# A change to a kernel

A Trainium2 kernel in raw Bass. Each change is traced through the code before it is run; then its result is given, and at the end why.

## The inputs

The reference program's inputs, by name, type and shape:

~~~text
x: float32 [6250, 256]
src: int32 [100000]
dst: int32 [100000]
L0_gnn_W: float32 [512, 256]
L0_gnn_b: float32 [256]
L0_mix_t: float32 [4]
L0_mix_w_qkv: float32 [256, 384]
L0_mix_mem_kv: float32 [2, 4, 32, 4]
L0_mix_w_out: float32 [128, 256]
L0_mix_b_out: float32 [256]
L0_mix_g_out: float32 [256]
L0_mix_g_pre: float32 [256]
L0_ffn_Wr: float32 [256, 8]
L0_ffn_br: float32 [8]
L0_ffn_ln_g: float32 [8, 256]
L0_ffn_ln_b: float32 [8, 256]
L0_ffn_W1: float32 [8, 256, 1024]
L0_ffn_b1: float32 [8, 1024]
L0_ffn_W2: float32 [8, 1024, 256]
L0_ffn_b2: float32 [8, 256]
~~~

## The kernel

This version passes the check below. Parts that the changes do not touch are left out, as marked.

~~~python
from contextlib import ExitStack
import concourse.bass as bass
from concourse import mybir
F32 = mybir.dt.float32
BF16 = mybir.dt.bfloat16
F32R = mybir.dt.float32r
I32 = mybir.dt.int32
U32 = mybir.dt.uint32
ALU = mybir.AluOpType
ACT = mybir.ActivationFunctionType
AX = mybir.AxisListType.X
ds = bass.ds
P = 128
N = 6250
D = 256
DC = D // P
NT = (N + P - 1) // P
# ... lines 18 to 20 left out
EFULL, EREST = EDGES // P, EDGES % P
EJ, EP = 7, EROWS // 7
NOWHERE = 1 << 20
STEPS_J = 7
STEP_BLOCK = 8
S_GROUP = 4
BLOCKS = (EFULL + 1 + (NT - 1) + STEP_BLOCK - 1) // STEP_BLOCK
# ... lines 28 to 32 left out
ACCW = D + 2
HEADS, HD = 4, 32
HID = HEADS * HD
MEM = 4
SPLITS = 4
KVW = 2 * HID + 2
EXPERTS, HIDDEN = 8, 1024
HC = HIDDEN // P
MT = 2 * P
# ... lines 42 to 54 left out
    def after(self, ins):
        self.count = self.count + 1
        ins.then_inc(self.sem, 1)
        self.eng.wait_ge(self.sem, self.count)
def until(eng, sem, value):
    if isinstance(value, int) and value <= 0:
        return
    eng.wait_ge(sem, value)
def stand_alone(eng, passed):
    eng.sem_inc(passed, 1)
def repeat(eng, links, body, first, end):
    start = links.count if links else 0
    body(first)
    if end - first <= 1:
        return
    per = (links.count - start) if links else 0
    with eng.Fori(first + 1, end) as i:
        if links:
            links.count = start + (i - first) * per if per else start
# ... lines 74 to 79 stand in the diff
def build_program(nc, x, src, dst, gnn_W, gnn_b, w_qkv, mem_kv, w_out, b_out, g_out, g_pre,
                  Wr, br, ln_g, ln_b, W1, b1, W2, b2, out):
    ctx = ExitStack()
    with ctx:
# ... lines 84 to 91 left out
        def dram(name, shape, dt=F32):
            return nc.dram_tensor(name, shape, dt, kind="Internal").ap()
# ... lines 94 to 96 left out
        s_d = dram("s_d", (NT, P, D))
# ... lines 98 to 108 left out
        def lend(stage, n):
            at = taken[stage]
            taken[stage] += n
            if stage != "a":
                assert at + n <= EXPERTS * HC * D - LATE
                return w2s[:, LATE + at:LATE + at + n]
            if at + n <= LATE:
                return w2s[:, at:at + n]
            at = max(at, LATE)
            taken[stage] = at + n
            at += NT * KVW - LATE
            assert at + n <= EXPERTS * DC * HIDDEN
            return w1s[:, at:at + n]
# ... lines 122 to 133 left out
        w_outs = lend("a", D)
# ... lines 135 to 145 left out
        ek = zs_flat[:, 0:8 * HID].rearrange("p (t d) -> p t d", t=8)
        kmax, kmaxb, kmaxrow, ctxs, ctxT = (xn_flat[:, k * HID:(k + 1) * HID] for k in range(5))
# ... lines 148 to 151 left out
        G = sb("G", [P, STEP_BLOCK, ACCW])
        S, S_r = shared("S", [P, 2, S_GROUP, P])
        S_flat = S[:, :, :, :].rearrange("p a b n -> p (a b n)")
        GW = STEP_BLOCK * ACCW
        G_half = [G, ring[:, 0:GW].rearrange("p (k w) -> p k w", w=ACCW)]
        S_half = [S, ring[:, GW:GW + 2 * S_GROUP * P].rearrange("p (a b n) -> p a b n", a=2, b=S_GROUP)]
# ... lines 158 to 171 left out
        ident = sb("ident", [P, P])
        iota = sb("iota", [P, P])
        before = sb("before", [P, P], BF16)
# ... lines 175 to 177 left out
        r16 = sb("r16", [P, NT])
# ... lines 179 to 183 left out
        cnt = sb("cnt", [P, EXPERTS], BF16)
        used = [0]
        def tiny(n):
# ... lines 187 to 193 stand in the diff
        u_s = lend("b", D)
        bacc = lend("b", HIDDEN)
        bres = lend("b", D)
        b2s = lend("b", D)
        w_qu = lend("b", DC * (HID + D)).rearrange("p (c n) -> p c n", c=DC)
        bg_bc, bo_bc, go_bc, M2, sB = (lend("b", D) for _ in range(5))
        drow_flat = lend("b", P * STEPS_J)[0:1, :]
        acc_at = drow_flat.bitcast(I32)
        cmpb = lend("b", 14 * 32).bitcast(BF16).rearrange("p (j d) -> p j d", j=14)
        sqj = lend("b", D)
        bsplit = lend("b", D // 2).bitcast(BF16)
# ... lines 205 to 208 left out
        ub_low, ub_a, ub_b, ub_acc = ub(w2s[:, 0:2 * RT * D]), ub(lend("c", 2 * RT * D)), ub(lend("c", 2 * RT * D)), ub(acc_flat)
# ... lines 210 to 221 left out
        xe = [inacc(2 * PAYW).rearrange("p (j w) -> p j w", w=PAYW) for _ in range(2)]
        xhi, xlo = ([inacc(DC * MT, acc_r_flat) for _ in range(2)] for _ in range(2))
        w1hi, w1lo = (inacc(DC * HIDDEN, acc_r_flat).rearrange("p (k n) -> p k n", n=HIDDEN) for _ in range(2))
        w1_end = moe_at[0]
        hhi, hlo = (inacc(HC * MT, acc_r_flat) for _ in range(2))
        b1c = [inacc(HC) for _ in range(2)]
        wid = [inacc(4).rearrange("p (j k) -> p j k", k=2) for _ in range(2)]
        nid = [inacc(2).bitcast(I32) for _ in range(2)]
# ... lines 230 to 264 left out
        qm = tiny2(HEADS)
        qsum = tiny2(HEADS)
        rq = tiny2(HEADS)
# ... lines 268 to 281 left out
        rn, nrm, ss6, ratio, nbias, dl, e2, w1, w2 = (tiny3(RT) for _ in range(9))
        ve, sd, rsd = (tiny3(RT, 2) for _ in range(3))
        st6, lg, mx, ix = tiny3(RT, 6), tiny3(RT, 8), tiny3(RT, 8), tiny3(RT, 8)
        mv, ixf, posf = tiny3(RT, 2), tiny3(RT, 2), tiny3(RT, 2)
        posi = [tiny3(RT, 2).bitcast(I32) for _ in range(2)]
# ... lines 287 to 293 left out
        bank = [ctx.enter_context(nc.psum_tensor(f"bank{i}", [P, 512], F32)) for i in range(8)]
        names = """consts_pool consts_dve weights_in neigh_in dve_links act_links sort_links edges_written edges_in
# ... lines 296 to 298 left out
            s_built p_ready acc_done waits_passed
            xa_in kv_mm kv_act kv_dve kmaxT km_ready kmaxrowT kmaxrow_ready mk_exp ek_sub ek_exp ctx_mm
            ctx_ready ctxT_mm ctxT_ready M2_mm M2_ready
            xb_in sb_in qu_mm qu_evac q_sub q_exp q_ready qT_mm qT_sb o_mm o_evac o_nrm bu_ready bu_out u_out
            w1_in w2raw_in w2_split w2_out bf_mm bf_evac fold_done b1_mm late_free w2_in
# ... lines 304 to 308 left out
        pair = {n: [sem(f"{n}{h}") for h in range(2)] for n in (
            "x_in", "var_ready", "ln_sd", "xn_ready", "s_ready", "xnT_mm", "xnT_ready", "z_mm", "z_ready", "z_out", "xnT_out", "s_out",
            "u_in", "b_in", "x1_out", "scattered",
# ... lines 312 to 317 stand in the diff
        W1_FREE = [g for g in range(GROUPS) if GROUP_AT[g] * PAYW < w1_end][-1]
        def part(it, half):
            return 2 * it + half if it else 1
# ... lines 321 to 323 left out
        s_t = s_d.rearrange("t p d -> p t d")
        bu_t = bu_d.rearrange("t p d -> p t d")
        out_t = out.rearrange("(t p) d -> p t d", p=P)
        def moe_tiles(eng, links, body):
            def two(turn):
                body(2 * turn, 0)
                body(2 * turn + 1, 1)
# ... lines 331 to 342 left out
        def load_w2(eng, first, end, done):
            for e in range(first, end):
                eng.dma_start(w2s_r[:, e * HC * D:(e + 1) * HC * D].bitcast(F32R), w2hi_d[e]).then_inc(done, 16)
        def split(eng, links, hi, lo, v):
            links.after(eng.tensor_copy(hi.bitcast(F32R), v))
            return eng.tensor_tensor(lo.bitcast(F32R), v, hi, ALU.subtract)
        SPLIT_AT = EXPERTS + 1
        SPLIT_END = SPLIT_AT + EXPERTS * SPLITS
        block = ctx.enter_context(nc.Block())
        @block.sync
        def _(sp):
            def load_x(i):
                for h in range(2):
                    until(sp, pair["x_in"][h], 16 * i)
# ... lines 357 to 373 left out
            def stores(i, first=False):
                store_unit(i, 0, 6 * i, 3)
                if not first:
# ... lines 377 to 387 left out
            def load_a(t):
                until(sp, s["kv_mm"], t)
# ... lines 390 to 392 left out
            sp.wait_ge(s["kv_mm"], NT)
            sp.dma_start(xTs[:, :], xnT_d[0]).then_inc(s["xb_in"], 16)
            sp.dma_start(sB[:, :], s_d[0]).then_inc(s["sb_in"], 16)
            def store_b(t):
                sp.wait_ge(s["bu_ready"], t + 1)
                sp.dma_start(bu_d[ds(t, 1), :, 0:D].rearrange("o p d -> (o p) d"), b_s).then_inc(s["bu_out"], 16)
            def io_b(t, first=False, last=False):
                if not last:
                    sp.wait_ge(s["qu_mm"], t + 1)
                    sp.dma_start(xTs[:, :], xnT_d[ds(t + 1, 1)].rearrange("o p d -> (o p) d")).then_inc(s["xb_in"], 16)
                sp.wait_ge(s["qu_evac"], t + 1)
                sp.dma_start(bu_d[ds(t, 1), :, D:2 * D].rearrange("o p d -> (o p) d"), u_s).then_inc(s["u_out"], 16)
                if not first:
                    store_b(t - 1)
                    sp.dma_start(sB[:, :], s_d[ds(t, 1)].rearrange("o p d -> (o p) d")).then_inc(s["sb_in"], 16)
            def io_load(t, to, frm):
                io_b(t)
                sp.dma_start(to, frm).then_inc(s["w1_in"], 16)
            def w1_of(e):
                return (w1s[:, ds(e * (DC * HIDDEN), DC * HIDDEN)].rearrange("p (c n) -> p c n", c=DC),
                        W1[ds(e, 1)].rearrange("o (c p) n -> p (o c) n", p=P))
            def store_split(e, q, n):
                sp.wait_ge(s["w2_split"], n + 1)
                for to, frm in ((w2hi_d, w2hi), (w2lo_d, w2lo)):
                    sp.dma_start(to[ds(e, 1), :, q * QW:(q + 1) * QW].rearrange("o p n -> (o p) n"), frm).then_inc(s["w2_out"], 16)
            def io_split(t, q):
                io_b(t)
                n = t - SPLIT_AT
                e = n - q * EXPERTS
                if e > 0:
                    store_split(e - 1, q, n - 1)
                elif q > 0:
                    store_split(EXPERTS - 1, q - 1, n - 1)
                sp.dma_start(w2raw.rearrange("p (c n) -> p c n", n=D),
                             w2_parts[ds(e, 1), q].rearrange("o p c n -> p (o c) n")).then_inc(s["w2raw_in"], 16)
            io_b(0, first=True)
            sp.wait_ge(s["M2_ready"], 1)
            for t in range(1, SPLIT_AT):
                io_load(t, *w1_of(t - 1))
            for t in range(SPLIT_AT, SPLIT_END):
                io_split(t, (t - SPLIT_AT) // EXPERTS)
            io_b(SPLIT_END)
# ... lines 435 to 440 left out
                sp.dma_start(b, bu_t[:, t0:t0 + nt, 0:D]).then_inc(pair["b_in"][g % 2], 16)
            load_ub(0)
            load_ub(1)
            for t in range(SPLIT_END + 1, NT - 1):
                io_b(t)
            io_b(NT - 1, last=True)
            store_b(NT - 1)
            sp.wait_ge(s["u_out"], 16 * NT)
            sp.wait_ge(s["bu_out"], 16 * NT)
            load_ub(2)
            load_ub(3)
            for g in range(GROUPS):
# ... lines 453 to 475 left out
            def load_xe(t, h, turn):
                r = sp.value_load(moetab[0:1, ds(t, 1)], min_val=0, max_val=PADROW)
                until(sp, s["xe_free"], t - 1)
                sp.dma_start(xe[h], bucket_d[ds(r, MT), :].rearrange("(j p) w -> p j w", p=P)).then_inc(pair["xe_in"][h], 16)
            def load_xes(turn):
                for h in range(2):
                    load_xe(2 * turn + h, h, turn)
# ... lines 483 to 485 left out
        def _(pool):
            def iota_f(ap, pattern, base, mult):
                return pool.iota(ap, pattern=pattern, base=base, channel_multiplier=mult, allow_small_or_imprecise_dtypes=True)
# ... lines 489 to 498 left out
            def add_unit(i, h, t0, nt):
                pool.wait_ge(pair["xn_ready"][h], i + 1)
                until(pool, pair["s_out"][h], 16 * i)
                pool.tensor_tensor(ss[h][:, 0:nt, :], x_all[:, ds(t0, nt), :], xn[h][:, 0:nt, :], ALU.add).then_inc(pair["s_ready"][h], 1)
# ... lines 503 to 536 left out
            for step in range(STEP_BLOCK * BLOCKS):
                half, k = step // STEP_BLOCK % 2, step % STEP_BLOCK
# ... lines 539 to 541 left out
                pool.indirect_dma_start(out=G_half[half][:, k, 0:D], out_offset=None, in_=z_d[:, :],
                                        in_offset=bass.IndirectOffsetOnAxis(ap=srcT[:, step:step + 1], axis=0)
                                        ).then_inc(g_in[half][k // S_GROUP], 16)
# ... lines 545 to 572 left out
            def add_y(t, par, j):
# ... lines 574 to 576 left out
                pool.indirect_dma_start(out=out[:, :], out_offset=bass.IndirectOffsetOnAxis(ap=nid[par][:, j:j + 1], axis=0),
                                        in_=ys[par][:, j, :], in_offset=None, compute_op=ALU.add).then_inc(s["y_add"], 16)
# ... lines 579 to 591 left out
        def _(act):
# ... lines 593 to 630 left out
            for to, frm in ((w_qu[:, :, HID:HID + D], gnn_W[0:D, :].rearrange("(c p) n -> p c n", p=P)),
# ... lines 632 to 642 left out
                act.dma_start(to, frm).then_inc(s["weights_in"], 16)
                n_w += 1
            with nc.allow_non_contiguous_dma(reason="small parameters, transposed once"):
# ... lines 646 to 651 left out
                act.dma_start(mv1[:, 0:HID], mem_kv[1].rearrange("h d m -> m (h d)")).then_inc(s["weights_in"], 16)
            assert n_w + 3 * DC + 2 == N_WEIGHTS
            act.wait_ge(s["unsorted_ready"], 2)
            with act.If(act.value_load(flag[0:1, 0:1], min_val=0, max_val=1) > 0):
                act.dma_start(kept_d, edges_d).then_inc(s["edges_kept"], 16)
                act.wait_ge(s["edges_kept"], 16)
                def feed(row):
                    until(act, s["row_out"], 32 * row)
# ... lines 660 to 670 left out
            act.activation(r16[:, :], t49, ACT.Sqrt).then_inc(s["sd_ready"], 1)
            def kv(t):
                act.wait_ge(s["kv_mm"], t + 1)
                act.activation(kv_all[:, ds(t, 1), 0:2 * HID].rearrange("p o w -> p (o w)"), bank[4][:, 0:2 * HID], ACT.Copy,
                               scale=r16[:, ds(t, 1)]).then_inc(s["kv_act"], 1)
# ... lines 676 to 679 left out
            act.activation(mkT[:, :], mkT[:, :], ACT.Exp).then_inc(s["mk_exp"], 1)
            def exp_k(g, nt=8, rows=P):
                act.wait_ge(s["ek_sub"], g + 1)
                act.activation(ek[0:rows, 0:nt, :], ek[0:rows, 0:nt, :], ACT.Exp).then_inc(s["ek_exp"], 1)
            for g in range(6):
                exp_k(g)
# ... lines 686 to 692 stand in the diff
                act.activation(nrmB, ssB, ACT.Sqrt).then_inc(s["o_nrm"], 1)
            def copy_qT(t):
                act.wait_ge(s["qT_mm"], t + 1)
# ... lines 696 to 716 stand in the diff
                    act.wait_ge(s["y_ready"], part(g, first // 3))
                    y = acc[:, t0 + first:t0 + min(first + 3, nt), 0:D]
                    a = act.activation(y, y, ACT.Relu)
# ... lines 720 to 737 left out
            def r_xT(g):
                nt = GROUP_LEN[g]
                until(act, s["lg_mm"], g)
                for half in range((nt + 2) // 3):
                    act.wait_ge(s["xT_mm"], part(g, half))
                    left = min(nt - 3 * half, 3)
                    if left > 2:
                        act.activation(xT6[:, 3 * half + 2, :], bank[2 * half + 1][:, 0:D], ACT.Copy)
                    n = min(left, 2)
                    act.activation(xT6[:, 3 * half:3 * half + n, :], bank[2 * half][:, 0:n * D].rearrange("p (t d) -> p t d", d=D),
                                   ACT.Copy).then_inc(s["xT_ready"], 1)
            def r_e2(g):
                nt = GROUP_LEN[g]
                act.wait_ge(s["pick_ready"], g + 1)
                act.activation(e2[:, 0:nt], dl[:, 0:nt], ACT.Exp).then_inc(s["e2_ready"], 1)
# ... lines 753 to 795 left out
        def _(dve):
# ... lines 797 to 812 left out
            dve.tensor_scalar(ident[:, :], iota[:, :], pcol, None, ALU.is_equal).then_inc(s["consts_dve"], 1)
# ... lines 814 to 817 left out
            def stats(i, h, t0, nt):
# ... lines 819 to 828 left out
                dve.tensor_scalar(mean_rstd[:, 1, ds(t0, nt)], mv6[:, 0:nt, 1], EPS_LN, None, ALU.add).then_inc(pair["var_ready"][h], 1)
# ... lines 830 to 874 left out
            def sort_edges():
# ... lines 876 to 894 left out
                def sort_row(row):
# ... lines 896 to 909 left out
                    dve.tensor_scalar(at_i[:, 1:2], pos_f, float(P), None, ALU.add).then_inc(s["row_pos"], 1)
# ... lines 911 to 917 left out
            def tables():
# ... lines 919 to 939 left out
                dve.tensor_scalar(d128, dcol, float(P), None, ALU.mult).then_inc(s["ecol_ready"], 1)
# ... lines 941 to 949 left out
            dve.tensor_scalar(go_bc[:, :], go_bc[:, :], float(D) ** 0.5, None, ALU.mult).then_inc(s["consts_dve"], 1)
# ... lines 951 to 957 left out
            for j in range(STEPS_J):
                a = dve.tensor_scalar(steps_f[:, j, 1, :], steps_e[:, j, 1, :], d128[:, j:j + 1], None, ALU.subtract)
            a.then_inc(s["stepsf_ready"], 1)
            z_unit(UN - 1, 1, 3)
            for k, tab in ((0, srcT), (1, dstT)):
                to = tab[:, :].rearrange("e (p j) -> e j p", j=STEPS_J)
                for half, (j0, j1) in enumerate(((0, 4), (4, 7))):
                    dve.wait_ge(s["stepT_ready"], 2 * k + half + 1)
                    a = dve.tensor_copy(to[:, j0:j1, :], bank[2 * k + half][:, 0:(j1 - j0) * P].rearrange("e (j p) -> e j p", p=P))
# ... lines 967 to 969 left out
            L.after(dve.tensor_tensor(t49, var49, rstd, ALU.mult))
            L.after(dve.tensor_tensor(t49, t49, rstd, ALU.mult))
            dve.tensor_scalar(t49, t49, float(D), None, ALU.mult).then_inc(s["rstd_ready"], 1)
            dve.wait_ge(s["sd_ready"], 1)
            L.after(dve.tensor_scalar(r16[:, :], r16[:, :], TINY, None, ALU.max))
            L.after(dve.reciprocal(r16[:, :], r16[:, :]))
            dve.tensor_scalar(r16[:, :], r16[:, :], float(D) ** 0.5, None, ALU.mult).then_inc(s["rstd_ready"], 1)
# ... lines 977 to 982 left out
            dve.memset(G_half[1][:, :, D:ACCW], 1.0)
            dve.memset(kmax, -3e38)
            dve.memset(kv_all[:, :, 2 * HID:KVW], 1.0).then_inc(s["consts_dve"], 1)
            dve.wait_ge(s["drow_in"], 16)
            L.after(dve.tensor_scalar(acc_at, drow_flat, float(PAYW), None, ALU.mult))
            def build_S(group, half, slot):
                dve.tensor_tensor(S_half[half][:, slot, :, :], iota[:, :].rearrange("p (o n) -> p o n", o=1).to_broadcast([P, S_GROUP, P]),
                                  dstT[:, ds(S_GROUP * group, S_GROUP)].rearrange("p (g o) -> p g o", o=1).to_broadcast([P, S_GROUP, P]),
                                  ALU.is_equal).then_inc(s["s_built"], 1)
            def walk(i, half, hooks={}):
                _, places = nc.values_load_multi_w_load_instructions(
                    acc_at[0:1, ds(STEP_BLOCK * i, STEP_BLOCK)], engines=[mybir.EngineType.DVE], min_val=0, max_val=NT * PAYW,
                    skip_runtime_bounds_check_because="a count of at most NT tiles, times the width of one")
                for k in range(STEP_BLOCK):
                    step = STEP_BLOCK * i + k
                    if k % S_GROUP == 0:
                        until(dve, s["p_ready"], step - S_GROUP)
                        build_S(2 * i + k // S_GROUP + 2, 1 - half, k // S_GROUP)
# ... lines 1001 to 1007 stand in the diff
            build_S(1, 0, 1)
            L.after(dve.tensor_copy(bres[0:EXPERTS, :], b2s[0:EXPERTS, :]))
            for k in range(3):
                to = brows[32 * k:32 * k + EXPERTS, :]
                L.after(dve.tensor_copy(brows[0:EXPERTS, :] if k == 0 else bsplit[0:EXPERTS, :], bres[0:EXPERTS, :]))
                part_k = brows[0:EXPERTS, :] if k == 0 else bsplit[0:EXPERTS, :]
                if k:
                    dve.tensor_copy(to, part_k)
                if k < 2:
                    L.after(dve.tensor_tensor(bres[0:EXPERTS, :], bres[0:EXPERTS, :], part_k, ALU.subtract))
            dve.wait_ge(s["consts_pool"], 2)
            dve.tensor_copy(acc[:, 0:NT, ID_AT:ID_AT + 1].rearrange("p t o -> p (t o)"), idcol)
            def kmax_tile(t, rows=P):
                dve.wait_ge(s["kv_act"], t + 1)
# ... lines 1022 to 1028 stand in the diff
            L.after(dve.tensor_reduce(km2, kmem, AX, ALU.max))
            L.after(dve.tensor_tensor(km1, km1, km2, ALU.max))
            dve.tensor_copy(kmaxb, km1.to_broadcast([P, HID])).then_inc(s["km_ready"], 1)
            dve.wait_ge(s["kmaxrowT"], 1)
            L.after(dve.tensor_copy(kmaxrow, bank[6][:, 0:P]))
            dve.tensor_tensor(mkT[:, :], mkT[:, :], kmaxrow[0:MEM], ALU.subtract).then_inc(s["kmaxrow_ready"], 1)
            def sub_k(g, nt=8, rows=P):
                until(dve, s["ctx_mm"], g + 0)
                dve.wait_ge(s["kv_act"], NT)
                dve.tensor_tensor(ek[0:rows, 0:nt, :], kv_all[0:rows, ds(8 * g, nt), 0:HID],
                                  kmaxrow[0:rows].rearrange("p (o d) -> p o d", o=1).to_broadcast([rows, nt, HID]),
                                  ALU.subtract).then_inc(s["ek_sub"], 1)
            A2 = NT - 1
            blocks(lambda i, h, turn: walk(i, h, {0: lambda: sub_k(i - A2)}), A2, A2 + 6)
            sub_k(6, 1, TAIL)
            dve.wait_ge(s["ctx_mm"], 7)
            L.after(dve.reciprocal(rS, bank[5][:, HID:HID + 1]))
            dve.scalar_tensor_tensor(out=ctxs, in0=bank[5][:, 0:HID], scalar=rS, in1=headmask,
                                     op0=ALU.mult, op1=ALU.mult).then_inc(s["ctx_ready"], 1)
# ... lines 1048 to 1069 stand in the diff
            def b_o2(t):
                dve.wait_ge(s["o_nrm"], t + 1)
                dve.wait_ge(s["sb_in"], 16 * (t + 1))
                until(dve, s["bu_out"], 16 * t)
                L.after(dve.tensor_scalar(rnB, nrmB, TINY, None, ALU.max))
                L.after(dve.reciprocal(rnB, rnB))
# ... lines 1076 to 1086 stand in the diff
                c = bacc[0:EXPERTS, n * 512:(n + 1) * 512]
                dve.scalar_tensor_tensor(out=c, in0=bank[5][0:EXPERTS, :], scalar=ident[0:EXPERTS, ds(e, 1)],
                                         in1=c, op0=ALU.mult, op1=ALU.add).then_inc(s["bf_evac"], 1)
            def with_split(hooks):
                def more(t):
                    n = t - SPLIT_AT - 1
                    def split_w2():
# ... lines 1094 to 1117 stand in the diff
            L.after(dve.reciprocal(rdeg[:, :], rdeg[:, :]))
            def r_y(g):
                t0, nt = GROUP_AT[g], GROUP_LEN[g]
                dve.wait_ge(pair["u_in"][g % 2], 16 * (g // 2 + 1))
                for tt in range(nt):
                    y = acc[:, t0 + tt, 0:D]
                    a = dve.scalar_tensor_tensor(out=y, in0=y, scalar=rdeg[:, t0 + tt:t0 + tt + 1], in1=ub_of[g][0][:, tt, :],
                                                 op0=ALU.mult, op1=ALU.add)
                    if tt % 3 == 2 or tt == nt - 1:
                        a.then_inc(s["y_ready"], 1)
            def r_x1(g):
# ... lines 1129 to 1133 left out
                for tt in range(nt):
                    x1 = acc[:, t0 + tt, 0:D]
                    a = dve.scalar_tensor_tensor(out=x1, in0=x1, scalar=rn[:, tt:tt + 1], in1=ub_of[g][1][:, tt, :],
                                                 op0=ALU.mult, op1=ALU.add)
# ... lines 1138 to 1146 left out
                dve.tensor_scalar(ve[:, 0:nt, 0:1], mv[:, 0:nt, 1:2], EPS_LN, None, ALU.add)
                dve.tensor_scalar(ve[:, 0:nt, 1:2], mv[:, 0:nt, 1:2], 1.0 + EPS_LN, EPS_LN * EPS_LN, ALU.mult, ALU.add
                                  ).then_inc(s["ve_ready"], 1)
            def r_scale(g):
# ... lines 1151 to 1153 left out
                dve.tensor_tensor(ratio[:, 0:nt].rearrange("p (t o) -> p t o", o=1), sd[:, 0:nt, 1:2], rsd[:, 0:nt, 0:1], ALU.mult)
                dve.scalar_tensor_tensor(out=nbias[:, 0:nt].rearrange("p (t o) -> p t o", o=1), in0=mv[:, 0:nt, 0:1], scalar=-1.0,
                                         in1=rsd[:, 0:nt, 1:2], op0=ALU.mult, op1=ALU.mult).then_inc(s["scale_ready"], 1)
            def r_pick(g):
                nt, tail = GROUP_LEN[g], g == GROUPS - 1
                dve.wait_ge(s["lg_mm"], g + 1)
                L.after(dve.tensor_tensor(lg[:, 0:nt, :], bank[6][:, 0:nt * EXPERTS].rearrange("p (t e) -> p t e", e=EXPERTS),
                                          ratio[:, 0:nt].rearrange("p (t o) -> p t o", o=1).to_broadcast([P, nt, EXPERTS]), ALU.mult))
                L.after(dve.tensor_tensor(lg[:, 0:nt, :], lg[:, 0:nt, :],
                                          br_bc.rearrange("p (o e) -> p o e", o=1).to_broadcast([P, nt, EXPERTS]), ALU.add))
# ... lines 1164 to 1175 left out
                if tail:
                    L.after(dve.memset(picked[:, nt - 1, :], 0.0))
                    L.after(dve.tensor_tensor(picked[0:TAIL, nt - 1, :], oh1[0:TAIL, nt - 1, :], oh2[0:TAIL, nt - 1, :], ALU.add))
                n = nt - 1 if tail else nt
                L.after(dve.tensor_tensor(picked[:, 0:n, :], oh1[:, 0:n, :], oh2[:, 0:n, :], ALU.add))
                dve.tensor_tensor(dl[:, 0:nt], mx[:, 0:nt, 1], mx[:, 0:nt, 0], ALU.subtract).then_inc(s["pick_ready"], 1)
            def r_place(g):
# ... lines 1183 to 1185 left out
                dve.tensor_reduce(dcnt[:, :], picked[:, 0:nt, :].rearrange("p t e -> p e t"), AX, ALU.add)
                dve.wait_ge(s["rank_mm"], g + 1)
                L.after(dve.tensor_tensor(rk[:, 0:nt, :], bank[5][:, 0:nt * EXPERTS].rearrange("p (t e) -> p t e", e=EXPERTS),
                                          eoff.rearrange("p (o e) -> p o e", o=1).to_broadcast([P, nt, EXPERTS]), ALU.add))
                dve.tensor_tensor(wv[:, 0:nt, :], rk[:, 0:nt, :], oh1[:, 0:nt, :], ALU.mult)
                L.after(dve.tensor_tensor(pp[:, 0:nt, :], rk[:, 0:nt, :], oh2[:, 0:nt, :], ALU.mult))
                dve.tensor_reduce(posf[:, 0:nt, 0], wv[:, 0:nt, :], AX, ALU.add)
                L.after(dve.tensor_reduce(posf[:, 0:nt, 1], pp[:, 0:nt, :], AX, ALU.add))
                dve.tensor_copy(posi[g % 2][:, 0:nt, :], posf[:, 0:nt, :])
                dve.tensor_tensor(cnt[:, :], cnt[:, :], dcnt[:, :], ALU.add)
                dve.wait_ge(s["e2_ready"], g + 1)
                L.after(dve.tensor_scalar(w1[:, 0:nt], e2[:, 0:nt], 1.0, None, ALU.add))
                L.after(dve.reciprocal(w1[:, 0:nt], w1[:, 0:nt]))
                L.after(dve.tensor_tensor(w2[:, 0:nt], e2[:, 0:nt], w1[:, 0:nt], ALU.mult))
                def per_row(v):
                    return v[:, 0:nt].rearrange("p (t o) -> p t o", o=1).to_broadcast([P, nt, EXPERTS])
                dve.tensor_tensor(wv[:, 0:nt, :], oh1[:, 0:nt, :], per_row(w1), ALU.mult)
                L.after(dve.tensor_tensor(wt[:, 0:nt, :], oh2[:, 0:nt, :], per_row(w2), ALU.mult))
                dve.tensor_tensor(acc[:, t0:t0 + nt, W_AT:W_AT + EXPERTS], wv[:, 0:nt, :], wt[:, 0:nt, :], ALU.add).then_inc(s["pay_ready"], 1)
# ... lines 1205 to 1210 stand in the diff
            r_x1(0)
            r_scale(0)
            for g in range(1, GROUPS):
# ... lines 1214 to 1226 left out
            dve.tensor_tensor(padpos_i, padpos, cf, ALU.add)
            L.after(dve.tensor_scalar(ci, cf, float(MT - 1), None, ALU.add))
            L.after(dve.tensor_scalar(ci, ci, 8, None, ALU.logical_shift_right))
            L.after(dve.tensor_copy(ntf, ci))
            L.after(dve.tensor_tensor_scan(ce, ones49[:, 0:EXPERTS], ntf, 0.0, ALU.mult, ALU.add))
            L.after(dve.tensor_scalar(dl8, ntf, -float(MT), float(CAP), ALU.mult, ALU.add))
            L.after(dve.scalar_tensor_tensor(out=j8, in0=ce, scalar=pcol, in1=dl8, op0=ALU.is_le, op1=ALU.mult, accum_out=rc))
            L.after(dve.scalar_tensor_tensor(out=j8, in0=ce, scalar=pcol, in1=ones49[:, 0:EXPERTS], op0=ALU.is_le, op1=ALU.mult, accum_out=ec))
            L.after(dve.scalar_tensor_tensor(out=rc, in0=pcol, scalar=float(MT), in1=rc, op0=ALU.mult, op1=ALU.add))
# ... lines 1236 to 1247 left out
            def first_weights(t, q, e):
                dve.wait_ge(s["w1hi_ready"], MOE_PARTS * t + q + 1)
                cols = slice(q * PART, (q + 1) * PART)
                dve.tensor_tensor(w1lo[:, :, cols].bitcast(F32R), w1_part(e, q), w1hi[:, :, cols], ALU.subtract).then_inc(s["w1_ready"], 1)
            def turned(t, par, e):
# ... lines 1253 to 1256 left out
                dve.tensor_tensor(xlo[par].bitcast(F32R), bank[4][:, :], xhi[par], ALU.subtract).then_inc(s["xs_ready"], 1)
# ... lines 1258 to 1268 left out
            def moe(i, par):
# ... lines 1270 to 1279 left out
                for q in range(MOE_PARTS):
                    if in_range(i, 2):
                        first_weights(i + 2, q, e)
                    if in_range(i, 1):
                        dve.wait_ge(s["h_hi"], MOE_PARTS * (i + 1) + q + 1)
                        cols = slice(q * 2 * MT, (q + 1) * 2 * MT)
                        dve.tensor_tensor(hlo[:, cols].bitcast(F32R), raw[q % 2], hhi[:, cols], ALU.subtract).then_inc(s["h_split"], 1)
# ... lines 1287 to 1295 left out
        def _(pe):
# ... lines 1297 to 1346 left out
            for k in range(2):
                for half, (j0, j1) in enumerate(((0, 4), (4, 7))):
                    for j in range(j0, j1):
                        m = pe.transpose(bank[2 * k + half][:, (j - j0) * P:(j - j0 + 1) * P], steps_f[:, j, k, :], ident[:, :])
# ... lines 1351 to 1354 left out
            def follow(spare=7):
                pe.matmul(bank[spare][:, 0:P], before[:, :], ones_b[:, :], start=True, stop=True)
            def walk(i, half, turn, hooks={}):
                if -1 in hooks:
                    hooks[-1]()
                for k in range(STEP_BLOCK):
                    step = STEP_BLOCK * i + k
# ... lines 1362 to 1375 stand in the diff
                for c in range(DC):
                    m = pe.matmul(bank[4][:, 0:2 * HID], xTs[:, c * P:(c + 1) * P], w_kv[:, c, :], start=(c == 0), stop=(c == DC - 1))
                m.then_inc(s["kv_mm"], 1)
            pe.wait_ge(s["consts_dve"], 4)
# ... lines 1380 to 1390 stand in the diff
                pe.wait_ge(s["ek_exp"], g + 1)
                if g == 0:
                    pe.wait_ge(s["kv_act"], NT)
                for j in range(nt):
                    m = pe.matmul(bank[5][:, 0:HID + 2], ek[0:rows, j, :],
                                  kv_all[0:rows, ds(8 * g + j, 1), HID:KVW].rearrange("p o w -> p (o w)"),
                                  start=False, stop=last, skip_group_check=True)
                m.then_inc(s["ctx_mm"], 1)
# ... lines 1399 to 1411 stand in the diff
                until(pe, s["qu_evac"], t)
                for c in range(DC):
                    m = pe.matmul(bank[4][:, 0:HID + D], xTs[:, c * P:(c + 1) * P], w_qu[:, c, :], start=(c == 0), stop=(c == DC - 1))
# ... lines 1415 to 1421 stand in the diff
                pe.matmul(bank[6][:, P:P + D], qT_s, M2[:, :], start=True, stop=True).then_inc(s["o_mm"], 1)
            def bfold(e, n):
                until(pe, s["bf_evac"], 2 * e + n)
                for c in range(DC):
                    m = pe.matmul(bank[5][0:EXPERTS, :], lnb[:, c, :], w1s[:, ds((e * DC + c) * HIDDEN + n * 512, 512)],
                                  start=(c == 0), stop=(c == DC - 1))
# ... lines 1428 to 1451 stand in the diff
                t0, nt = GROUP_AT[g], GROUP_LEN[g]
                for half in range((nt + 2) // 3):
                    pe.wait_ge(s["pay_x"], part(g, half))
                    for tt in range(3 * half, min(3 * half + 3, nt)):
                        at = (tt - 3 * half) % 2 * D
                        for c in range(DC):
                            m = pe.transpose(bank[2 * half + (tt - 3 * half) // 2][:, at + c * P:at + (c + 1) * P],
                                             acc[:, t0 + tt, c * P:(c + 1) * P], ident[:, :])
                    m.then_inc(s["xT_mm"], 1)
                    follow()
            def r_logits(g):
                nt = GROUP_LEN[g]
                for half in range((nt + 2) // 3):
                    pe.wait_ge(s["xT_ready"], part(g, half))
                    for tt in range(3 * half, min(3 * half + 3, nt)):
# ... lines 1467 to 1470 left out
                follow()
            def r_rank(g):
                pe.wait_ge(s["pick_ready"], g + 1)
                for tt in range(GROUP_LEN[g]):
                    to = bank[5][:, tt * EXPERTS:(tt + 1) * EXPERTS]
                    pe.matmul(to, before[:, :], picked[:, tt, :], start=True, stop=False)
                    for b in range(tt):
                        pe.matmul(to, ones_b[:, :], picked[:, b, :], start=False, stop=False)
                    m = pe.matmul(to, ones_b[:, :], cnt[:, :], start=False, stop=True)
                m.then_inc(s["rank_mm"], 1)
                follow()
# ... lines 1482 to 1491 left out
            def turn_x(t, par, turn):
                pe.wait_ge(pair["xe_in"][par], 16 * (turn + 1))
                until(pe, s["xs_ready"], t)
# ... lines 1495 to 1498 left out
            def layer1(t, par, q):
# ... lines 1500 to 1504 left out
                for half in range(2):
                    c = 2 * q + half
                    to = bank[q][:, half * MT:(half + 1) * MT]
# ... lines 1508 to 1514 left out
            def layer2(t, par, q, e):
                n = MOE_PARTS * t + q
                to = [bank[6 + par][:, j * D:(j + 1) * D] for j in range(2)]
# ... lines 1518 to 1563 left out
def kernel(**inputs):
# ... lines 1565 to 1570 left out
    for name in _INS:
        a = _np.ascontiguousarray(inputs[name])
        arrays[f"in_{name}_dram"] = a
        args.append(nc.dram_tensor(f"in_{name}_dram", a.shape, _mybir.dt.from_np(a.dtype), kind="ExternalInput").ap())
# ... lines 1575 to 1578 left out
~~~

## The check

Each version is built for the chip and then run in the instruction-level simulator with its race detector on. The run must end, and the outputs must be finite and agree with the reference within bounds. A version can fail by a data race, a semaphore race, a deadlock, NaN or inf, wrong values, a read of memory that it has not written, or a refusal by the build. The simulator fills memory that was never written with NaN and refuses most reads of bytes that still belong to an earlier tile.

## Change 1, to the kernel above

~~~diff
--- before.py
+++ after.py
@@ -74,6 +74,15 @@
         body(i)
     if links:
         links.count = start + (end - first) * per
+def banks_of_walk(steps, early_end):
+    early, late = (0, 1, 2, 3, 6, 7), (0, 1, 2, 3, 7)
+    used, places = {}, []
+    for step in range(steps):
+        order = early if step < early_end else late
+        b = min(order, key=lambda k: used.get(k, -1))
+        places.append((b, used.get(b, -1) + 1))
+        used[b] = step
+    return places
 def blocks(body, first, end):
     for i in range(first, end):
         body(i, i % 2, i // 2)
@@ -187,7 +196,7 @@
             used[0] += n
             assert used[0] <= 200
             return small[:, used[0] - n:used[0]]
-        q_s = lend("b", HID)
+        q_s = [lend("b", HID) for _ in range(2)]
         qT_s = lend("b", HID)
         o_s = lend("b", D)
         b_s = lend("b", D)
@@ -312,6 +321,7 @@
             "xe_in", "w2l_in")}
         g_in = [[sem(f"g_in{h}{k}") for k in range(STEP_BLOCK // S_GROUP)] for h in range(2)]
         UN = 8
+        WALK = banks_of_walk(STEP_BLOCK * BLOCKS, STEP_BLOCK * (NT - 1))
         def scattered_by(g):
             return 32 * sum(GROUP_LEN[g % 2:g + 1:2])
         SCATTERED = [scattered_by(GROUPS - 1 - (GROUPS - 1 - h) % 2) for h in range(2)]
@@ -686,7 +696,7 @@
             exp_k(6, 1, TAIL)
             def exp_q(t):
                 act.wait_ge(s["q_sub"], t + 1)
-                act.activation(q_s, q_s, ACT.Exp).then_inc(s["q_exp"], 1)
+                act.activation(q_s[t % 2], q_s[t % 2], ACT.Exp).then_inc(s["q_exp"], 1)
             def norm_o(t):
                 act.wait_ge(s["o_evac"], t + 1)
                 L.after(act.activation(sqj, o_s, ACT.Square, accum_out=ssB))
@@ -696,21 +706,21 @@
                 until(act, s["o_mm"], t)
                 act.activation(qT_s, bank[6][:, 0:P], ACT.Copy).then_inc(s["qT_sb"], 1)
             def mix(t):
-                exp_q(t)
-                norm_o(t - 1)
-                copy_qT(t)
+                if t >= 2:
+                    norm_o(t - 2)
+                if 0 < t <= NT:
+                    copy_qT(t - 1)
+                if t < NT:
+                    exp_q(t)
             def mix_and_fold(t):
                 mix(t)
-                j = t - 24
-                if t == 24:
+                j = t - 32
+                if j == 0:
                     act.wait_ge(s["bf_mm"], 2 * EXPERTS)
                 w = w1s[:, ds(j * HIDDEN, HIDDEN)]
                 act.activation(w, w, ACT.Copy, scale=lng[:, ds(j, 1)]).then_inc(s["fold_done"], 1)
-            exp_q(0)
-            copy_qT(0)
-            for t in range(1, NT):
-                (mix_and_fold if 24 <= t < 40 else mix)(t)
-            norm_o(NT - 1)
+            for t in range(NT + 2):
+                (mix_and_fold if 32 <= t < 48 else mix)(t)
             def r_relu(g):
                 t0, nt = GROUP_AT[g], GROUP_LEN[g]
                 for first in range(0, nt, 3):
@@ -1001,7 +1011,7 @@
                     dve.wait_ge(s["p_ready"], step + 1)
                     until(dve, s["acc_done"], step)
                     to = acc_flat[:, ds(places[k], ACCW)]
-                    dve.tensor_tensor(to, to, bank[k % 4][:, 0:ACCW], ALU.add).then_inc(s["acc_done"], 1)
+                    dve.tensor_tensor(to, to, bank[WALK[step][0]][:, 0:ACCW], ALU.add).then_inc(s["acc_done"], 1)
                     if k in hooks:
                         hooks[k]()
             build_S(0, 0, 0)
@@ -1022,7 +1032,8 @@
                 until(dve, s["kv_dve"], t)
                 dve.tensor_tensor(kmax[0:rows], kv_all[0:rows, ds(t, 1), 0:HID].rearrange("p o w -> p (o w)"), kmax[0:rows],
                                   ALU.max).then_inc(s["kv_dve"], 1)
-            blocks(lambda i, h, turn: walk(i, h, {7: lambda: kmax_tile(i)}), 0, NT - 1)
+            blocks(lambda i, h, turn: walk(i, h, {3: lambda: kmax_tile(i - 1)} if i else {}), 0, NT - 1)
+            kmax_tile(NT - 2)
             kmax_tile(NT - 1, TAIL)
             dve.wait_ge(s["kmaxT"], 1)
             dve.tensor_reduce(km1, bank[6][:, 0:P], AX, ALU.max)
@@ -1048,22 +1059,25 @@
             dve.wait_ge(s["ctxT_mm"], 1)
             dve.tensor_copy(ctxT, bank[6][:, 0:P]).then_inc(s["ctxT_ready"], 1)
             dve.wait_ge(s["M2_mm"], 1)
-            dve.tensor_copy(M2[:, :], bank[7][:, 0:D]).then_inc(s["M2_ready"], 1)
-            q4 = q_s.rearrange("p (h d) -> p h d", h=HEADS)
+            dve.tensor_copy(M2[:, :], bank[4][:, 0:D]).then_inc(s["M2_ready"], 1)
+            q4 = [v.rearrange("p (h d) -> p h d", h=HEADS) for v in q_s]
             def heads(v):
                 return v.rearrange("p (h o) -> p h o", o=1).to_broadcast([P, HEADS, HD])
             def b_q1(t):
+                q = q4[t % 2]
                 dve.wait_ge(s["qu_mm"], t + 1)
-                L.after(dve.tensor_scalar(q_s, bank[4][:, 0:HID], r16[:, ds(t, 1)], None, ALU.mult))
-                L.after(dve.tensor_reduce(qm, q4, AX, ALU.max))
-                dve.tensor_tensor(q4, q4, heads(qm), ALU.subtract).then_inc(s["q_sub"], 1)
+                until(dve, s["qT_mm"], t - 1)
+                L.after(dve.tensor_scalar(q_s[t % 2], bank[4][:, 0:HID], r16[:, ds(t, 1)], None, ALU.mult))
+                L.after(dve.tensor_reduce(qm, q, AX, ALU.max))
+                dve.tensor_tensor(q, q, heads(qm), ALU.subtract).then_inc(s["q_sub"], 1)
                 until(dve, s["u_out"], 16 * t)
                 dve.tensor_tensor(u_s, bank[4][:, HID:HID + D], bg_bc[:, :], ALU.add).then_inc(s["qu_evac"], 1)
             def b_q2(t):
+                q = q4[t % 2]
                 dve.wait_ge(s["q_exp"], t + 1)
-                L.after(dve.tensor_reduce(qsum, q4, AX, ALU.add))
+                L.after(dve.tensor_reduce(qsum, q, AX, ALU.add))
                 L.after(dve.reciprocal(rq, qsum))
-                dve.tensor_tensor(q4, q4, heads(rq), ALU.mult).then_inc(s["q_ready"], 1)
+                dve.tensor_tensor(q, q, heads(rq), ALU.mult).then_inc(s["q_ready"], 1)
             def b_o1(t):
                 dve.wait_ge(s["o_mm"], t + 1)
                 dve.tensor_tensor(o_s, bank[6][:, P:P + D], bo_bc[:, :], ALU.add).then_inc(s["o_evac"], 1)
@@ -1076,11 +1090,14 @@
                 L.after(dve.scalar_tensor_tensor(out=o_s, in0=o_s, scalar=rnB, in1=go_bc[:, :], op0=ALU.mult, op1=ALU.mult))
                 dve.tensor_tensor(b_s, o_s, sB[:, :], ALU.add).then_inc(s["bu_ready"], 1)
             B0 = A2 + 6
-            def b_hooks(t, first=False):
-                hk = {0: lambda: b_q1(t), 3: lambda: b_q2(t)}
-                if not first:
-                    hk[1] = lambda: b_o1(t - 1)
-                    hk[6] = lambda: b_o2(t - 1)
+            def b_hooks(t):
+                hk = {}
+                if t < NT:
+                    hk[3] = lambda: b_q1(t)
+                    hk[6] = lambda: b_q2(t)
+                if t >= 2:
+                    hk[0] = lambda: b_o1(t - 2)
+                    hk[5] = lambda: b_o2(t - 2)
                 return hk
             def b_fold(e, n):
                 dve.wait_ge(s["bf_mm"], 2 * e + n + 1)
@@ -1094,24 +1111,20 @@
                         dve.wait_ge(s["w2raw_in"], 16 * (n + 1))
                         until(dve, s["w2_out"], 32 * n)
                         split(dve, L, w2hi, w2lo, w2raw).then_inc(s["w2_split"], 1)
-                    return {**hooks(t), 5: split_w2}
+                    return {**hooks(t), 1: split_w2}
                 return more
             def fold_hooks(t):
-                hk = b_hooks(t)
-                e = t - 16
-                hk[4] = lambda: (until(dve, s["bf_evac"], 2 * e), b_fold(e, 0))
-                hk[7] = lambda: b_fold(e, 1)
-                return hk
-            walk(B0, B0 % 2, b_hooks(0, True))
-            for first, end, hooks in ((1, SPLIT_AT + 1, b_hooks), (SPLIT_AT + 1, 16, with_split(b_hooks)), (16, 24, with_split(fold_hooks)),
-                                      (24, SPLIT_END + 1, with_split(b_hooks)), (SPLIT_END + 1, NT, b_hooks)):
+                n = t - 16
+                return {**b_hooks(t), 4: lambda: (until(dve, s["bf_evac"], n), b_fold(n // 2, n % 2))}
+            for first, end, hooks in ((0, SPLIT_AT + 1, b_hooks), (SPLIT_AT + 1, 16, with_split(b_hooks)), (16, 32, with_split(fold_hooks)),
+                                      (32, SPLIT_END + 1, with_split(b_hooks)), (SPLIT_END + 1, NT + 1, b_hooks)):
                 blocks(lambda i, h, turn: walk(i, h, hooks(i - B0)), B0 + first, B0 + end)
-                if end == 24:
+                if end == 32:
                     dve.wait_ge(s["b1_mm"], 1)
                     dve.tensor_copy(b1T[:, :].rearrange("p (e c) -> p c e", c=HC),
                                     bank[5][:, 0:HC * EXPERTS].rearrange("p (c e) -> p c e", e=EXPERTS))
-            walk(B0 + NT, (B0 + NT) % 2, {1: lambda: b_o1(NT - 1), 6: lambda: b_o2(NT - 1)})
             blocks(lambda i, h, turn: walk(i, h), B0 + NT + 1, BLOCKS)
+            b_o1(NT - 1)
             dve.wait_ge(s["acc_done"], STEP_BLOCK * BLOCKS)
             deg = acc[:, 0:NT, D:D + 1].rearrange("p t o -> p (t o)")
             L.after(dve.tensor_scalar(rdeg[:, :], deg, 1.0, None, ALU.max))
@@ -1205,6 +1218,7 @@
                 dve.wait_ge(s["pay_ready"], g + 1)
             r_y(0)
             r_y(1)
+            b_o2(NT - 1)
             dve.memset(picked[:, :, :], 0.0)
             L.after(dve.memset(padrow, 0.0))
             dve.tensor_scalar(padrow[:, ID_AT:ID_AT + 1], pcol, float(NT * P), None, ALU.add).then_inc(s["late_free"], 1)
@@ -1362,14 +1376,11 @@
                     if k % S_GROUP == 0:
                         pe.wait_ge(g_in[half][k // S_GROUP], 16 * S_GROUP * (turn + 1))
                         pe.wait_ge(s["s_built"], 2 * i + k // S_GROUP + 1)
-                    until(pe, s["acc_done"], step - 3)
-                    pe.matmul(bank[k % 4][:, 0:ACCW], S_half[half][:, k // S_GROUP, k % S_GROUP, :], G_half[half][:, k, :], start=True, stop=True).then_inc(s["p_ready"], 1)
-                    if k in (3, 5, 7):
-                        follow()
+                    to, free = WALK[step]
+                    until(pe, s["acc_done"], free)
+                    pe.matmul(bank[to][:, 0:ACCW], S_half[half][:, k // S_GROUP, k % S_GROUP, :], G_half[half][:, k, :], start=True, stop=True).then_inc(s["p_ready"], 1)
                     if k in hooks:
                         hooks[k]()
-                        if k in (3, 7):
-                            follow()
             def kv(t):
                 pe.wait_ge(s["xa_in"], 16 * (t + 1))
                 until(pe, s["kv_act"], t)
@@ -1380,11 +1391,10 @@
             blocks(lambda i, h, turn: walk(i, h, turn, {6: lambda: kv(i)}), 0, NT - 1)
             kv(NT - 1)
             pe.wait_ge(s["kv_dve"], NT)
+            pe.wait_ge(s["acc_done"], STEP_BLOCK * (NT - 1))
             pe.transpose(bank[6][:, 0:P], kmax, ident[:, :]).then_inc(s["kmaxT"], 1)
-            follow()
             pe.wait_ge(s["km_ready"], 1)
             pe.transpose(bank[6][:, 0:P], kmaxb, ident[:, :]).then_inc(s["kmaxrowT"], 1)
-            follow()
             pe.wait_ge(s["mk_exp"], 1)
             pe.matmul(bank[5][:, 0:HID + 2], mkT[:, :], mv1[:, :], start=True, stop=False, skip_group_check=True)
             def ctx_mm(g, nt=8, rows=P, last=False):
@@ -1399,13 +1409,10 @@
             A2 = NT - 1
             blocks(lambda i, h, turn: walk(i, h, turn, {7: lambda: ctx_mm(i - A2)}), A2, A2 + 6)
             ctx_mm(6, 1, TAIL, True)
-            follow()
             pe.wait_ge(s["ctx_ready"], 1)
             pe.transpose(bank[6][:, 0:P], ctxs, ident[:, :]).then_inc(s["ctxT_mm"], 1)
-            follow()
             pe.wait_ge(s["ctxT_ready"], 1)
-            pe.matmul(bank[7][:, 0:D], ctxT, w_outs, start=True, stop=True).then_inc(s["M2_mm"], 1)
-            follow(4)
+            pe.matmul(bank[4][:, 0:D], ctxT, w_outs, start=True, stop=True).then_inc(s["M2_mm"], 1)
             pe.wait_ge(s["M2_ready"], 1)
             def qu(t):
                 pe.wait_ge(s["xb_in"], 16 * (t + 1))
@@ -1415,7 +1422,8 @@
                 m.then_inc(s["qu_mm"], 1)
             def turn_q(t):
                 pe.wait_ge(s["q_ready"], t + 1)
-                pe.transpose(bank[6][:, 0:P], q_s, ident[:, :]).then_inc(s["qT_mm"], 1)
+                until(pe, s["o_evac"], t)
+                pe.transpose(bank[6][:, 0:P], q_s[t % 2], ident[:, :]).then_inc(s["qT_mm"], 1)
             def mix_out(t):
                 pe.wait_ge(s["qT_sb"], t + 1)
                 until(pe, s["o_evac"], t)
@@ -1428,24 +1436,25 @@
                 m.then_inc(s["bf_mm"], 1)
             B0 = A2 + 6
             def b_hooks(t):
-                return {-1: lambda: qu(t), 5: lambda: turn_q(t), 7: lambda: mix_out(t)}
+                hk = {}
+                if t < NT:
+                    hk[-1] = lambda: qu(t)
+                if t:
+                    hk[4] = lambda: turn_q(t - 1)
+                    hk[6] = lambda: mix_out(t - 1)
+                return hk
             def fold_hooks(t):
-                hk = b_hooks(t)
-                e = t - 16
-                hk[3] = lambda: bfold(e, 0)
-                hk[6] = lambda: bfold(e, 1)
-                return hk
+                n = t - 16
+                return {**b_hooks(t), 1: lambda: bfold(n // 2, n % 2)}
             blocks(lambda i, h, turn: walk(i, h, turn, b_hooks(i - B0)), B0, B0 + 16)
             pe.wait_ge(s["w1_in"], 16 * EXPERTS)
-            blocks(lambda i, h, turn: walk(i, h, turn, fold_hooks(i - B0)), B0 + 16, B0 + 24)
+            blocks(lambda i, h, turn: walk(i, h, turn, fold_hooks(i - B0)), B0 + 16, B0 + 32)
             pe.wait_ge(s["bf_evac"], 2 * EXPERTS)
             for c in range(HC):
                 m = pe.matmul(bank[5][:, c * EXPERTS:(c + 1) * EXPERTS], bacc[0:EXPERTS, c * P:(c + 1) * P], ident[0:EXPERTS, 0:EXPERTS],
                               start=True, stop=True)
             m.then_inc(s["b1_mm"], 1)
-            follow()
-            blocks(lambda i, h, turn: walk(i, h, turn, b_hooks(i - B0)), B0 + 24, B0 + NT)
-            walk(B0 + NT, (B0 + NT) % 2, (B0 + NT) // 2)
+            blocks(lambda i, h, turn: walk(i, h, turn, b_hooks(i - B0)), B0 + 32, B0 + NT + 1)
             blocks(lambda i, h, turn: walk(i, h, turn), B0 + NT + 1, BLOCKS)
             pe.wait_ge(s["acc_done"], STEP_BLOCK * BLOCKS)
             def r_turn(g):
~~~

### Trace

1. The diff, hunk by hunk.
 - `banks_of_walk` and `WALK` assign a PSUM bank and an `acc_done` value to each step: six banks (0,1,2,3,6,7) before step 384, five (0,1,2,3,7) after.
 - `q_s` becomes two buffers of HID.
 - ACT: `mix(t)` runs `norm_o(t-2)`, `copy_qT(t-1)`, `exp_q(t)`. The fold moves to t 32..47, and the loop covers t 0..50.
 - DVE walk reads `bank[WALK[step][0]]`. `kmax_tile(i-1)` moves to hook 3. M2 moves to bank 4.
 - DVE B stage: `b_o1(t-2)` at 0, `b_q1(t)` at 3, `b_o2(t-2)` at 5, `b_q2(t)` at 6. `split_w2` moves from 5 to 1, and one fold per block sits at 4. `b_o1(48)` and `b_o2(48)` come at the end.
 - PE: `follow()` calls are removed and an `acc_done` 384 wait is added. `turn_q(t-1)` is at 4, `mix_out(t-1)` at 6, `bfold` at 1.
 - The SP queue is unchanged.

2. `WALK` by hand. Steps 0..5 take banks 0,1,2,3,6,7 with free 0. Step 6 takes bank 0 with free 1, the `acc_done` count after step 0. Step 383 is bank 7; step 384 takes bank 0, last used at 378, so free is 379. The wait `until(pe, s["acc_done"], free)` covers the DVE read of the same bank. NT is 49, so the boundary 8*48 = 384 matches the end of the kv blocks. `blocks` is a Python loop, so `step` is an integer index.

3. Do banks 6 and 7 still have readers when step 4 writes bank 6? Step 0 waits `s_built` >= 1, and DVE issues that build after its z copies and after waiting `sd_ready`, which ACT increments after its own earlier activations. ScalarE and VectorE queues are strict FIFO, as the Trainium skill's PSUM page states, so earlier readers are finished. The later transpose into bank 6 waits `acc_done` 384, past its last walk use.

4. M2 in bank 4. The last reader is ACT's kv copy; PE waited `kv_act` NT in `ctx_mm(0)`. `qu(0)` rewrites bank 4 only after `pe.wait_ge(s["M2_ready"], 1)`. Both directions are ordered.

5. kmax. In block i, hook 3 needs `kv_act` i, and PE's `kv(i-1)` was issued in block i-1. For i = 0 there is no hook; tiles 47 and 48 follow the loop. All 49 `kv_dve` increments occur.

6. q buffers. `b_q1(t)` writes `q_s[t % 2]` after `qT_mm` >= t-1, which is the completed transpose of q(t-2). At t = 2 it waits for 1, the transpose of q(0), issued in PE block 1. ACT's Exp waits `q_sub` t+1 and `b_q2` waits `q_exp` t+1.

7. Bank 6 in stage B. `turn_q(t-1)` waits `o_evac` >= t-1, which DVE's `b_o1(t-2)` supplies at hook 0 of the same block. `mix_out(t-1)` waits `qT_sb` t, so ACT's read precedes the next PE write. No two engines meet in bank 6 here.

8. Do ACT, PE and DVE cycle among themselves? In block t, DVE hook 0 needs `o_mm` t-1, from PE block t-1. ACT's `norm_o(t-2)` then runs; PE passes k=4 with `q_ready` t from DVE's previous block. `copy_qT(t-1)` and then `exp_q(t)` follow, before hook 6 needs `q_exp` t+1. These three advance by themselves.

9. Now SP joins. `io_b(t)` loads x(t+1) and waits `qu_evac` t+1, stores u, and for t > 0 calls `store_b(t - 1)`, whose first line is `sp.wait_ge(s["bu_ready"], t)` in value. The increment to t comes from `b_o2(t-1)`. With the new hooks, `b_o2(t-1)` runs in DVE block t+1 at hook 5. The x(t+1) load and the u store precede this wait, so `b_q1(t+1)` at hook 3 of block t+1 is served. Plain B blocks therefore advance: sB(t-1) was loaded by `io_b(t-1)` after `bu_ready` t-1, from DVE block t hook 5.

10. Does `split_w2` at hook 1 get its data? `SPLIT_AT = EXPERTS + 1` = 9. The DVE range with `with_split` begins at t = 10, n = 10-9-1 = 0, and hook 1 waits `s["w2raw_in"]` >= 16. SP issues that load in `io_split(9, 0)`, with n = 0, but only after its first line, `io_b(t)` with t = 9.
 - `io_b(9)` reaches `store_b(8)`, that is `sp.wait_ge(s["bu_ready"], 9)`.
 - `bu_ready` counts one per `b_o2`. `b_o2(0)` runs in block 2, so `b_o2(7)` runs in block 9 at hook 5 and leaves the count at 8.
 - The ninth, `b_o2(8)`, is hook 5 of DVE block 10.
 - DVE block 10 must pass hook 1 before hook 5, and hook 1 waits for the load behind `store_b(8)`.
 SP waits on DVE and DVE waits on SP. The queues run in program order, so neither passes.

11. Could the count be off by one? In the old code `b_o2(t-1)` ran at hook 6 of block t, so `b_o2(8)` finished in block 9, before block 10's split at hook 5. The new lag pushes `b_o2(8)` one block later, while the split has moved ahead of it within that block. The printed `hk[5] = lambda: b_o2(t - 2)` and `{**hooks(t), 1: split_w2}` fix the order. No other printed line increments `w2raw_in` or `bu_ready`.

12. Remaining places. Fold: n = t-16 runs 0..15; PE waits `bf_evac` n, supplied by hook 4 of the preceding block, and hook keys 0,1,3,4,5,6 do not collide. The tail: `b_o1(48)` has `o_mm` 49 from PE block t = 49, and `b_o2(48)` precedes `late_free`. `r_y(0)` and `r_y(1)` use loads issued before `store_b(48)`. The space for 128 more columns depends on `LATE`, which is left out; no refusal can be shown.

13. Weighing. Banks, buffers and tail are ordered by the waits quoted. The cycle at DVE block 10 does not depend on timing: DVE would hold at `w2raw_in` >= 16 with `bu_ready` at 8, and SP would hold at `bu_ready` >= 9. PE and ACT would then starve. The forecast is a deadlock, with no earlier fault found in the printed lines.

Verdict before the run: it deadlocks (chance of passing: 3 in 100).

### Result

The version deadlocked.

~~~text
DeadlockException: Deadlock detected!
simulate(): machine quiescent with 16 timeline(s) still parked — deadlock:
  Core 0: DVE waits for SP, SP waits for DVE.
  The program has branches, so an instruction said to be still to come may never run.
  Core 0: DVE is stuck at I-12306 (TensorCopy, kernel.py:357): w2raw_in (Sem168) is 0 and must be >= 16. SP I-347 (DMACopy, kernel.py:436) would add 16, but comes 2 instructions after I-345, where SP is stuck; 31 more instructions would add to it.
  Core 0: SP is stuck at I-345 (DMACopy, kernel.py:408): bu_ready (Sem164) is 8 and must be >= 9. DVE I-12357 (TensorTensor, kernel.py:1091) would add 1, but comes 24 instructions after I-12306, where DVE is stuck; 4
~~~

## Trying a fix

Step 10 found this cycle. `w2raw_in` at 0 of 16 is DVE's wait at hook 1 of block 10; `bu_ready` at 8 of 9 is SP's in `store_b(8)`. Step 10's order demands the split after `b_o2` at hook 5; hook 7 is free.

~~~diff
--- before.py
+++ after.py
@@ -1112,5 +1112,5 @@
                         until(dve, s["w2_out"], 32 * n)
                         split(dve, L, w2hi, w2lo, w2raw).then_inc(s["w2_split"], 1)
-                    return {**hooks(t), 1: split_w2}
+                    return {**hooks(t), 7: split_w2}
                 return more
             def fold_hooks(t):
~~~

In block t, `b_o2(t-2)` now releases `store_b(t-2)`, so SP reaches the w2 load before the split waits for it. The split of block t-1 already serves `store_split`. Keys 0, 3, 4, 5 and 6 do not collide with 7, and neither counts nor space change. Left-out loads or buffer overlaps in the tail could hide a later race, since the run stopped at block 10; a pass is likely. Chance of passing: 82 in 100.

The patched version passed the check.

The run confirms that the split at hook 7 cures the cycle; the patched version was not run on a chip. It gives up the early split of hook 1; the rest of the change stays. The forecast's "before the split waits" claims too much: DVE may reach the wait first, and SP can still meet it. `b_o2` at hook 1 with the split at hook 2 would give the same order (not run).

## Why change 1 failed

The rule comes from the code and the message: each engine passes its waits in program order, so a wait must not stand ahead of the work that lets another queue reach the increment it counts. In the kernel before the change, `b_o2(8)` ran at hook 6 of block 9, a block before the first split. A chip would hang too, since both semaphore waits are unsatisfiable.

The trace in hindsight. The forecast was right. Step 10 decided it, and step 11's comparison with the old hook order also holds on recount. Step 9 rightly cleared the plain B blocks, which have no wait on a later SP load ahead of hook 5. Step 3 leans on left-out lines for the earlier bank readers, and step 12 left the space question to the unprinted `LATE`. The result settles that doubt: the failing version built and reached the simulator. The patched version keeps the bank and q-buffer changes, and its pass bears out the trace's finding that the tail is ordered.

To carry over. When work is moved later, or a wait is moved earlier, in a software pipeline, recount every engine queue that waits on that work. Check that the engine that does the work does not need, directly or through other engines, an increment queued behind such a wait before it reaches the work.
